# A change to a kernel

A Trainium2 kernel in Tile. Each change is traced through the code before it is run; then its result is given, and at the end why.

## The kernel

This version passes the check below. Parts that the changes do not touch are left out, as marked.

~~~python
from contextlib import ExitStack
import concourse.bass as bass
import concourse.tile as tile
from concourse import mybir
from concourse._compat import with_exitstack
from concourse.masks import make_identity
F32 = mybir.dt.float32
AF = mybir.ActivationFunctionType
ALU = mybir.AluOpType
AX = mybir.AxisListType
PSUM = bass.MemoryType.PSUM
DRAM = bass.MemoryType.DRAM
P = 128
B, HW, C = 4, 64, 128
L = HW * HW
CH = 512
NCH = L // CH
RPC = CH // HW
# ... lines 19 to 32 stand in the diff
    return slice(t * P, (t + 1) * P)
def backwards(ap):
    *outer, (step, n) = ap.ap
    return bass.AP(ap.tensor, ap.offset + step * (n - 1), [*outer, [-step, n]])
def layer_norm(nc, ps, work, mean_of, x, out, eps):
    n = len(x)
    mean = ps.tile([P, CH], F32, tag="mm", name="ln_mean")
    for i in range(n):
        nc.tensor.matmul(mean, mean_of, x[i], start=i == 0, stop=i == n - 1)
    centred = work.tile([P, n, CH], F32, tag="ln_c", name="ln_centred")
    for i in range(n):
        nc.vector.tensor_sub(centred[:, i, :], x[i], mean)
    square = work.tile([P, n, CH], F32, tag="ln_s", name="ln_square")
    nc.scalar.activation(square, centred, AF.Square)
    var = ps.tile([P, CH], F32, tag="mm", name="ln_var")
# ... lines 48 to 50 left out
    nc.scalar.activation(sd, var, AF.Sqrt, bias=eps)
    nc.vector.reciprocal(sd, sd)
    for i in range(n):
        nc.vector.tensor_mul(out[i], centred[:, i, :], sd)
class Norms:
    def __init__(self, nc, cst, ident, channels, banks=4):
        self.nc, self.banks = nc, banks
        self.mean_of = constant(nc, cst, 1.0 / channels, "norm_mean", (P, P))
        self.mean_at = constant(nc, cst, 0.0, "norm_mean_at", (P, NCH // 4, 32))
        self.row = cst.tile([P, NCH // 4, P], F32, name="norm_row")
        for a in range(NCH // 4):
            nc.vector.memset(self.mean_at[:, a, a : a + 1], 1.0 / channels)
            for g in range(4):
                rows = slice(32 * g, 32 * g + 32)
                at = 32 * g + a
                nc.vector.tensor_copy(
                    self.row[rows, a, :], ident[rows, at : at + 1].to_broadcast([32, P])
                )
    def begin(self, ps, bufs):
        return ps.tile([P, CH], F32, tag="norm", name="norm_var", bufs=bufs)
    def centre(self, ps, work, var, a, xs, centred):
        nc, n = self.nc, len(xs[0])
        square = work.tile([P, 4, n, CH], F32, tag="norm_s", name="norm_square")
        for g in range(4):
            mean = ps.tile([P, CH], F32, tag="mm", name="norm_mean_ps", bufs=self.banks)
            for i in range(n):
                nc.tensor.matmul(mean, self.mean_of, xs[g][i], start=i == 0, stop=i == n - 1)
            for i in range(n):
                nc.vector.tensor_sub(centred[g][i], xs[g][i], mean)
                nc.scalar.activation(square[:, g, i, :], centred[g][i], AF.Square)
        for i in range(n):
            for g in range(4):
                nc.tensor.matmul(
# ... lines 84 to 87 left out
                    stop=a == NCH // 4 - 1 and i == n - 1,
                )
    def end(self, work, var, eps):
        r = work.tile([P, CH], F32, tag="norm_r", name="norm_r")
        self.nc.scalar.activation(r, var, AF.Sqrt, bias=eps)
        self.nc.vector.reciprocal(r, r)
        return r
    def scale(self, ps, r, a, centred):
        nc = self.nc
        step = 4 if self.banks > 3 else 2
        for first in range(0, 4, step):
            each = {}
            for g in range(first, first + step):
                rows = slice(32 * g, 32 * g + 32)
                each[g] = ps.tile([P, CH], F32, tag="mm", name="norm_each", bufs=self.banks)
                nc.tensor.matmul(each[g], self.row[rows, a, :], r[rows], start=True, stop=True)
            for g in each:
                for c in centred[g]:
                    nc.vector.tensor_mul(c, c, each[g])
def constant(nc, pool, value, name, shape=(P, 1)):
    t = pool.tile(list(shape), F32, name=name, tag=name)
    nc.vector.memset(t, value)
    return t
def loaded(nc, pool, src, name):
    t = pool.tile(list(src.shape), F32, name=name, tag=name)
# ... lines 113 to 115 left out
def attention(ctx, tc, a, x1):
    nc = tc.nc
    flag = ctx.enter_context(tc.tile_pool(name="at_f", bufs=1)).tile(
# ... lines 119 to 124 left out
def attention_of_small(ctx, tc, a, x1, flag):
    nc = tc.nc
    cst = ctx.enter_context(tc.tile_pool(name="at_c", bufs=1))
    NJ = L // P
# ... lines 129 to 131 left out
    ident = cst.tile([P, P], F32, name="ident")
# ... lines 133 to 144 left out
    largest = cst.tile([P, 3, B], F32, name="largest")
    dram = ctx.enter_context(tc.tile_pool(name="at_d", bufs=1, space=DRAM))
    def centred(b, big, work, ps):
        ln = big.tile([P, L], F32, tag="ln", name=f"ln_{b}")
        var = norms.begin(ps, 1)
        for n in range(NCH // 4):
            xs = []
            for c in range(4 * n, 4 * n + 4):
                x = work.tile([P, CH], F32, tag="x", name="x", bufs=8)
                nc.sync.dma_start(x, a["x"][:, b * L + c * CH : b * L + (c + 1) * CH])
                xs.append([x])
            norms.centre(ps, work, var, n, xs, [[ln[:, chunk(4 * n + g)]] for g in range(4)])
        return ln, norms.end(work, var, eps6)
# ... lines 158 to 161 left out
        sums = work.tile([P, 2, NCH], F32, tag="sums", name="sums")
# ... lines 163 to 195 left out
    def attend(stream, work, ps):
# ... lines 197 to 201 left out
        def scores(tag, size):
# ... lines 203 to 223 left out
            at = 0
# ... lines 225 to 252 left out
                nc.vector.tensor_add(total, chunk_state["first"], w)
# ... lines 254 to 277 left out
        def projected(slot, chunk_state):
# ... lines 279 to 291 left out
        turn = 0
        while ready or to_count or to_divide or to_project or later or not state["over"]:
# ... lines 294 to 297 left out
            if counting or (to_project and ending):
                slot = ps.tile([P, 3, CH], F32, tag="sb", name="sb")
                after = []
                if counting:
                    _, chunk_state, t, total = to_count.pop(0)
# ... lines 303 to 314 left out
            for tile_done in done:
                if added(*tile_done):
                    chunk_state, t, _ = tile_done
# ... lines 318 to 325 left out
    with (
        tc.tile_pool(name="ap_b", bufs=2) as big,
        tc.tile_pool(name="ap_w", bufs=2) as work,
        tc.tile_pool(name="ap_p", bufs=2, space=PSUM) as ps,
    ):
# ... lines 331 to 339 left out
        bound = cst.tile([P, 1], F32, name="bound")
# ... lines 341 to 346 left out
    with (
        tc.tile_pool(name="aa_b", bufs=2) as big,
        tc.tile_pool(name="aa_w", bufs=2) as work,
        tc.tile_pool(name="aa_p", bufs=1, space=PSUM) as ps,
        tc.manual_schedule(),
    ):
        def load(b):
            got = []
            for name, d in zip("qkv", kept[b]):
                t = big.tile(list(d.shape), F32, tag=name, name=f"{name}_at_{b}")
                nc.sync.dma_start(t, d)
                got.append(t)
            return got
# ... lines 360 to 369 left out
def attention_of_any(ctx, tc, a, x1):
    nc = tc.nc
    cst = ctx.enter_context(tc.tile_pool(name="at_c", bufs=1))
    big = ctx.enter_context(tc.tile_pool(name="at_b", bufs=2))
    work = ctx.enter_context(tc.tile_pool(name="at_w", bufs=2))
    dram = ctx.enter_context(tc.tile_pool(name="at_d", bufs=2, space=DRAM))
    ps = ctx.enter_context(tc.tile_pool(name="at_p", bufs=2, space=PSUM))
    ident = cst.tile([P, P], F32, name="ident")
# ... lines 378 to 385 left out
    NJ = L // P
    def load(b):
        x = big.tile([P, L], F32, tag="x", name=f"x_{b}")
        nc.sync.dma_start(x, a["x"][:, b * L : (b + 1) * L])
        ln = big.tile([P, L], F32, tag="ln", name=f"ln_{b}", bufs=1)
        for c in range(NCH):
            layer_norm(nc, ps, work, mean_of, [x[:, chunk(c)]], [ln[:, chunk(c)]], eps6)
        return x, ln
# ... lines 394 to 401 left out
            sums = work.tile([P, NCH], F32, tag="sums", name="sums")
            for c in range(NCH):
                pt = ps.tile([P, CH], F32, tag="mm", name="qk_ps")
# ... lines 405 to 425 left out
            pt = ps.tile([P, 8, 2, DH], F32, tag="mm", name="v_ps")
# ... lines 427 to 436 left out
    def attend(b, p, x, q, k, v):
        part = work.tile([P, 2, NJ, NCH], F32, tag="part", name="part", bufs=1)
# ... lines 439 to 451 left out
        nc.vector.tensor_reduce(top, part, AX.X, ALU.max, negate=True)
        for i in range(2):
            pt = ps.tile([P, CH], F32, tag="mm", name="top_ps")
# ... lines 455 to 498 left out
            pt = ps.tile([P, CH], F32, tag="mm", name="o_ps")
# ... lines 500 to 523 left out
def rnn(ctx, tc, a, x1, x2):
    nc = tc.nc
    cst = ctx.enter_context(tc.tile_pool(name="rn_c", bufs=1))
    ident = cst.tile([P, P], F32, name="ident")
# ... lines 528 to 531 left out
    half = constant(nc, cst, 0.5, "half")
# ... lines 533 to 538 left out
    work = ctx.enter_context(tc.tile_pool(name="rn_w", bufs=2))
# ... lines 540 to 552 left out
    with tc.tile_pool(name="rn_p", bufs=2, space=PSUM) as ps:
        pt = ps.tile([P, CH], F32, tag="one", name="guess_ps", bufs=1)
# ... lines 555 to 557 left out
        for c in range(NCH):
            for b in range(B):
                nc.scalar.activation(
# ... lines 561 to 563 left out
                    bias=guess,
                )
            for sweep in range(SWEEPS):
                for b in range(B):
# ... lines 568 to 578 left out
                    nc.vector.tensor_reduce(
                        moved[:, c * B + b : c * B + b + 1],
                        change,
                        AX.X,
# ... lines 583 to 589 left out
        most = cst.tile([P, 1], F32, name="most")
        nc.vector.reduce_max(most, moved, axis=AX.X)
        pt = ps.tile([P, CH], F32, tag="one", name="most_ps", bufs=1)
        nc.tensor.matmul(pt[0:1, :P], most, ident, start=True, stop=True)
        far = cst.tile([1, 1], F32, name="far")
        nc.vector.reduce_max(far, pt[0:1, :P], axis=AX.X)
        flag = cst.tile([1, 1], mybir.dt.int32, name="flag")
        nc.vector.tensor_scalar(flag, far, SETTLED, None, ALU.is_gt)
    with tc.If(nc.values_load(flag) > 0):
        one_by_one(tc, ident, vt, z, y, x1, x2)
def rnn_inputs(ctx, tc, a, x1, ident, eps5, z, stats):
    nc = tc.nc
    cst = ctx.enter_context(tc.tile_pool(name="ri_c", bufs=1))
    work = ctx.enter_context(tc.tile_pool(name="ri_w", bufs=2))
    ps = ctx.enter_context(tc.tile_pool(name="ri_p", bufs=2, space=PSUM))
    norms = Norms(nc, cst, ident, C)
    w_ffn = loaded(nc, cst, a["w_ffn"], "w_ffn")
    def centred(b):
        ln = work.tile([P, L], F32, tag="ln", name="ln_o")
        var = norms.begin(ps, 2)
        for n in range(NCH // 4):
            xs = []
            for c in range(4 * n, 4 * n + 4):
                x = work.tile([P, CH], F32, tag="x", name="x_wx", bufs=8)
                nc.sync.dma_start(x, x1[b][:, chunk(c)])
                xs.append([x])
            norms.centre(ps, work, var, n, xs, [[ln[:, chunk(4 * n + g)]] for g in range(4)])
        return ln, norms.end(work, var, eps5)
    ahead = centred(0)
    for b in range(B):
        ln, r = ahead
        if b + 1 < B:
            ahead = centred(b + 1)
        for c in range(NCH):
            if c % 4 == 0:
                norms.scale(ps, r, c // 4, [[ln[:, chunk(c + g)]] for g in range(4)])
            pt = ps.tile([P, CH], F32, tag="wx", name="wx_ps")
            nc.tensor.matmul(pt, w_ffn, ln[:, chunk(c)], start=True, stop=True)
            nc.scalar.copy(z[:, b, chunk(c)], pt)
            nc.vector.bn_stats(stats[:, b * NCH + c, :], z[:, b, chunk(c)])
def one_by_one(tc, ident, vt, z, y, x1, x2):
    nc = tc.nc
    with (
        tc.tile_pool(name="ob_w", bufs=2) as work,
        tc.tile_pool(name="ob_p", bufs=3, space=PSUM) as ps,
    ):
        steps = CH // B
        seq = z.rearrange("p b t -> p t b")
        done = y.rearrange("p b t -> p t b")
        for c in range(L // steps):
            pt = ps.tile([P, steps, B], F32, tag="step", name="step")
# ... lines 641 to 656 left out
                    skip_group_check=True,
                )
                nc.scalar.activation(done[:, t + 1, :], pt[:, s, :], AF.Sigmoid)
        for b in range(B):
            for c in range(NCH):
                x = work.tile([P, CH], F32, tag="x", name="x_one")
                nc.sync.dma_start(x, x1[b][:, chunk(c)])
                nc.vector.tensor_add(x, x, y[:, b, 1 + c * CH : 1 + (c + 1) * CH])
# ... lines 665 to 670 stand in the diff
            [dram.tile([P, ND, LP], F32, tag=f"{name}{b}{o}", name=f"{name}_{b}_{o}") for o in "rc"]
            for b in range(B)
        ]
    us, ys = stored("u"), stored("y")
    gates = [
        [dram.tile([P, ND, CH], F32, tag=f"z{b}{c}", name=f"z_{b}_{c}") for c in range(NCH)]
# ... lines 677 to 683 stand in the diff
    nc = tc.nc
    cst = ctx.enter_context(tc.tile_pool(name="si_c", bufs=1))
    big = ctx.enter_context(tc.tile_pool(name="si_b", bufs=1))
    work = ctx.enter_context(tc.tile_pool(name="si_w", bufs=2))
    ps = ctx.enter_context(tc.tile_pool(name="si_p", bufs=3, space=PSUM))
    ident = cst.tile([P, P], F32, name="ident")
    make_identity(nc, ident)
    norms = Norms(nc, cst, ident, C, banks=3)
    eps6 = constant(nc, cst, 1e-6, "eps6")
    w_in = loaded(nc, cst, a["w_in"], "w_in")
    w_conv = loaded(nc, cst, a["w_conv"], "w_conv")
    zeros = constant(nc, cst, 0.0, "zeros", (P, LP - L))
# ... lines 696 to 700 left out
    for i in range(4):
        rows = slice(32 * i, 32 * i + 32)
# ... lines 703 to 708 left out
    def centred(b):
        ln = big.tile([P, L], F32, tag="ln", name=f"ln_{b}", bufs=2)
        var = norms.begin(ps, 1)
        for n in range(NCH // 4):
            xs = []
            for c in range(4 * n, 4 * n + 4):
                x = work.tile([P, CH], F32, tag="x", name="x", bufs=6)
                nc.sync.dma_start(x, x2[b][:, chunk(c)])
                xs.append([x])
            yield
            yield
            norms.centre(ps, work, var, n, xs, [[ln[:, chunk(4 * n + g)]] for g in range(4)])
            yield
            yield
        centres[b] = ln, norms.end(work, var, eps6)
    def projected(b):
        ln, r = centres[b]
        xin = xins[b] = big.tile([P, ND, L], F32, tag="xin", name=f"xin_{b}", bufs=2)
        for c in range(NCH):
            if c % 4 == 0:
                norms.scale(ps, r, c // 4, [[ln[:, chunk(c + g)]] for g in range(4)])
            z = work.tile([P, ND, CH], F32, tag="z", name="z")
            for h in range(2 * ND):
                pt = ps.tile([P, CH], F32, tag="mm", name="in_ps")
# ... lines 733 to 736 left out
                    nc.vector.tensor_copy(xin[:, h, chunk(c)], pt)
                else:
                    nc.scalar.activation(z[:, h - ND, :], pt, AF.Silu)
            nc.sync.dma_start(gates[b][c], z)
            yield
    def convolved(b):
        for h in range(ND):
# ... lines 744 to 750 stand in the diff
                    pt = ps.tile([P, 4, CH], F32, tag="conv", name="conv_ps", bufs=1)
                    pt = [pt[:, r, :] for r in range(4)]
                for n, (dy, dx) in enumerate(taps):
                    left, right = max(0, -dx), min(HW, HW - dx)
                    for i in range(4):
                        first = (c0 + i) * RPC
                        top, end = max(first, -dy), min(first + RPC, HW - dy)
                        for r in range(4):
                            rows = slice(32 * r, 32 * r + 32)
                            to = pt[r][32 * i : 32 * i + 32, :].rearrange("p (h w) -> p h w", w=HW)
                            nc.tensor.matmul(
                                to[:, top - first : end - first, left:right],
                                diag[rows, h, 3 * (dy + 1) + dx + 1, :],
                                image[rows, top + dy : end + dy, left + dx : right + dx],
                                start=n == 0,
                                stop=n == len(taps) - 1,
                            )
                for r in range(4):
                    for i in range(4):
                        rows = slice(32 * i, 32 * i + 32)
                        nc.scalar.activation(
                            u[32 * r : 32 * r + 32, chunk(c0 + i)],
                            pt[r][rows, :],
                            AF.Silu,
                            bias=b_conv[rows, h, r : r + 1],
                        )
                yield
            by_columns = big.tile([P, L], F32, tag="uc", name=f"uc_{b}", bufs=2)
            nc.gpsimd.tensor_copy(
                by_columns.rearrange("p (w h) -> p w h", w=HW),
                u.rearrange("p (h w) -> p w h", w=HW),
            )
            for o, t in enumerate((u, by_columns)):
# ... lines 784 to 798 stand in the diff
        for other in others:
# ... lines 800 to 813 stand in the diff
    RINGS = 12, 4, 12
    C_RING = 9
    SKIP = CH - LANE
    ident = cst.tile([P, P], F32, name="ident")
    make_identity(nc, ident)
    ident32 = cst.tile([P, 32], F32, name="ident32")
    fold = cst.tile([P, HALF], F32, name="fold")
    for i in range(4):
        rows = slice(32 * i, 32 * i + 32)
        nc.vector.tensor_copy(ident32[rows], ident[rows, rows])
    for i in range(2):
        rows = slice(HALF * i, HALF * i + HALF)
        nc.vector.tensor_copy(fold[rows], ident[rows, rows])
    w_x = loaded(nc, cst, a["w_x"], "w_x")
    w_dt = cst.tile([P, K, P], F32, name="w_dt")
    one = cst.tile([P, 1], F32, name="one")
    nc.vector.reduce_sum(one, ident[:, R : R + 1 + DT_ROWS[1] : DT_ROWS[1]], axis=AX.X)
    for h, row in enumerate(DT_ROWS):
# ... lines 832 to 834 left out
    nc.scalar.activation(na, na, AF.Exp)
    nc.vector.tensor_scalar_mul(na, na, -1.0)
    skip = cst.tile([P, ND], F32, name="skip")
    nc.vector.reduce_sum(skip, ds.rearrange("p k h -> p h k"), axis=AX.X)
    skips = cst.tile([P, ND, HALF], F32, name="skips")
    for h in range(ND):
        nc.vector.tensor_scalar_mul(skips[:, h], fold, skip[:, h : h + 1])
    decays = cst.tile([P, RINGS[0] * 2 * LANE + 1], F32, name="decays")
    nc.vector.memset(decays, 0.0)
    states = cst.tile([P, RINGS[1] * 2 * LANE], F32, name="states")
# ... lines 845 to 850 stand in the diff
        n = slots[id(ring)]
        if n % (3 * NB) == 0:
            return (t.pair[0].g % (n // NB) * NB + t.nth) * 2 * LANE
        return t.p % n * 2 * LANE
    def window_of(ring, rows, g, n, at, other):
        places = [slot_of(ring, g.tiles[g.v.blocks.index(i)]) + g.h * LANE for i in range(NB)]
        first = ring[rows, places[0] + n * (T + 1) + at :]
        of = bass.AP(
            ring.tensor, first.offset, [first.ap[0], [places[1] - places[0], NB], [1, T]]
# ... lines 860 to 888 stand in the diff
            nc.tensor.matmul(
# ... lines 890 to 896 stand in the diff
            v.c_rows.rearrange("i n t -> n i t"),
            xd[64 : 64 + N].rearrange("n (i t) -> n i t", i=NB),
# ... lines 899 to 933 stand in the diff
            part = b_rows[32 : 32 + N, i].rearrange("n i t -> n (i t)")
# ... lines 935 to 941 stand in the diff
                b_ps[:, i : i + 2]
                .rearrange("p s (n o) -> p (s n) o", o=1)
# ... lines 944 to 972 stand in the diff
            self.v, self.h, self.q, self.g = v, h, q, g
            self.start = NB * g + g % 2
            self.tiles = []
        def decay(self, n):
            v = self.v
            at = 4 * self.q + n
            scale = na[:, v.k, self.h, at : at + 1]
            to, dt = window_of(decays, slice(0, P), self, n, 1, v.dt[:, self.h])
            nc.scalar.activation(to, dt, AF.Exp, scale=scale)
    class Tile:
        def __init__(self, p, pair, nth):
            self.p, self.pair, self.nth = p, pair, nth
            self.v, self.q = pair[0].v, pair[0].q
            self.block = self.v.blocks[nth]
            self.c_at = p % C_RING * 4 * T
        def load(self):
            nc.sync.dma_start(
                c_ring[:, self.c_at : self.c_at + 4 * T],
                self.v.c_rows[self.block, 4 * self.q : 4 * self.q + 4, :]
                .rearrange("(o n) t -> o (n t)", o=1)
                .to_broadcast([P, 4 * T]),
            )
        def fill(self):
            self.db = ps.tile([P, 2 * CH], F32, tag="db", name="db")
# ... lines 997 to 1013 stand in the diff
                if y is not None:
                    rows = slice(32 * idle, 32 * idle + 32)
                    nc.tensor.matmul(
                        y[:, idle // 2, :P], zeros[rows], zeros[rows], start=False, stop=False
                    )
# ... lines 1019 to 1035 stand in the diff
                order(self.slot(states)),
                order(self.slot(decays, 1 if self.v.back else 0)),
                order(self.db[:, SKIP:][:, : 2 * LANE]),
                0.0,
                ALU.mult,
                ALU.add,
            )
        def carry_out(self):
            if self.nth == NB - 1:
                nc.scalar.copy(self.carry(), self.edge(self.slot(states), self.v.outof))
        def times_c(self):
            first = c_ring[:, self.c_at :]
            c = bass.AP(
                c_ring.tensor, first.offset, [first.ap[0], [0, ND], [T, 4], [1, T]]
            )
            h, to = (
                self.slot(ring).rearrange("p (l n t) -> p l n t", n=4, t=T + 1)[
                    :, :, :, self.v.data
                ]
                for ring in (states, products)
            )
            nc.gpsimd.tensor_mul(to, h, c)
    summed = [None]
    def sum_of(pair, n):
        v, q = pair[0].v, pair[0].q
        if q == 0 and n == 0:
            v.y = ps.tile([P, 2, CH], F32, tag="y", name="y", bufs=1)
            summed.append(v.y)
        for r in range(2):
            rows = slice(HALF * r, HALF * r + HALF)
            for h, g in enumerate(pair):
                y = v.y[HALF * h : HALF * h + HALF, r, :W]
                begins = q == 0 and n == 0
                ends = q == Q - 1 and n == 3
                of, to = window_of(products, rows, g, n, v.data.start, y)
                nc.tensor.matmul(to, ident[rows, rows], of, start=begins, stop=ends)
# ... lines 1072 to 1116 stand in the diff
        def projections(p):
            nth, turn = divmod(p + BEFORE, TILES)
            if turn == 0 and nth < len(todo):
                v = todo[nth]
                v.steps, v.starts = project(v), nth * TILES
                v.goes_on = next(v.steps)
                running.append(v)
            for v in list(running):
                while v.goes_on is not None and p - v.starts >= v.goes_on:
                    v.goes_on = next(v.steps, None)
# ... lines 1127 to 1158 stand in the diff
                if g in range(len(pairs)):
                    sum_of(pairs[g], n)
            w, turn = divmod(p - 13, TILES)
            if turn == 0 and w in range(len(todo)):
                add_other(todo[w])
        def finished(p):
            w, turn = divmod(p - 25, TILES)
            if turn == 0 and w in range(len(todo)):
                finish(todo[w])
        for p in range(-BEFORE, max(at) + 12):
            finished(p)
            if p + 1 in at:
                at[p + 1].fill()
                at[p + 1].carry_in()
            if p - 1 in at:
                at[p - 1].carry_out()
            if p in at:
                at[p].scan()
            sums(p)
            if p in at:
                at[p].times_c()
            if p + 6 in at:
                at[p + 6].load()
# ... lines 1182 to 1187 stand in the diff
    cst = ctx.enter_context(tc.tile_pool(name="so_c", bufs=1))
    work = ctx.enter_context(tc.tile_pool(name="so_w", bufs=2))
    ps = ctx.enter_context(tc.tile_pool(name="so_p", bufs=4, space=PSUM))
    ident = cst.tile([P, P], F32, name="ident")
    make_identity(nc, ident)
    norms = Norms(nc, cst, ident, D)
    eps5 = constant(nc, cst, 1e-5, "eps5")
    norm = loaded(nc, cst, a["norm"], "norm")
    w_out = loaded(nc, cst, a["w_out"], "w_out")
    def centred(b):
        by_columns = work.tile([P, ND, L], F32, tag="yc", name=f"yc_{b}", bufs=1)
        nc.sync.dma_start(by_columns, ys[b][1][:, :, :L])
        other = by_columns.rearrange("p d (w h) -> p d h w", w=HW)
        t = work.tile([P, ND, L], F32, tag="t", name=f"ln_y_{b}")
        var = norms.begin(ps, 2)
        for n in range(NCH // 4):
            yn = []
            for c in range(4 * n, 4 * n + 4):
                y = work.tile([P, ND, CH], F32, tag="y", name="y", bufs=5)
                nc.sync.dma_start(y, ys[b][0][:, :, chunk(c)])
                for h in range(ND):
                    rows = y[:, h].rearrange("p (h w) -> p h w", w=HW)
                    nc.vector.tensor_add(rows, rows, other[:, h, c * RPC : (c + 1) * RPC, :])
                yn.append([y[:, h] for h in range(ND)])
            norms.centre(
                ps,
                work,
                var,
                n,
                yn,
                [[t[:, h, chunk(4 * n + g)] for h in range(ND)] for g in range(4)],
            )
        return t, norms.end(work, var, eps5)
    ahead = centred(0)
    for b in range(B):
        ln, r = ahead
        if b + 1 < B:
            ahead = centred(b + 1)
        for c in range(NCH):
            t = ln[:, :, chunk(c)]
            if c % 4 == 0:
                norms.scale(
# ... lines 1230 to 1233 left out
            for h in range(ND):
                nc.scalar.activation(
# ... lines 1236 to 1238 left out
                    scale=norm[:, 0, h : h + 1],
                    bias=norm[:, 1, h : h + 1],
# ... lines 1241 to 1252 left out
def experts(ctx, tc, a, x3, out):
    nc = tc.nc
    cst = ctx.enter_context(tc.tile_pool(name="ex_c", bufs=1))
    big = ctx.enter_context(tc.tile_pool(name="ex_b", bufs=1))
    work = ctx.enter_context(tc.tile_pool(name="ex_w", bufs=2))
    ps = ctx.enter_context(tc.tile_pool(name="ex_p", bufs=4, space=PSUM))
    dram = ctx.enter_context(tc.tile_pool(name="ex_d", bufs=1, space=DRAM))
    ident = cst.tile([P, P], F32, name="ident")
    make_identity(nc, ident)
    norms = Norms(nc, cst, ident, C)
    eps5 = constant(nc, cst, 1e-5, "eps5")
# ... lines 1264 to 1267 left out
    short = ctx.enter_context(ExitStack())
    passing = short.enter_context(tc.tile_pool(name="ex_s", bufs=1))
# ... lines 1270 to 1272 left out
    for pair in range(B // 2):
# ... lines 1274 to 1293 left out
                pt = ps.tile([P, CH], F32, tag="mm", name="gate_ps")
# ... lines 1295 to 1298 left out
        nc.scalar.activation(logits, logits, AF.Exp, bias=t[:, 0:1], accum_out=t[:, 1:2])
# ... lines 1300 to 1315 left out
                pl = ps.tile([P, 4, P], F32, tag="mm", name="ln_t_ps")
# ... lines 1317 to 1331 left out
    G, AHEAD = 4, 6
# ... lines 1333 to 1336 left out
    def load(n):
        if n >= 2 * SETS:
            return
        s, layer = order_of_use[n]
        w = fetched.tile([P, G, HID], F32, tag="weights", name="weights")
        nc.sync.dma_start(w, a[f"w{layer + 1}"][:, G * s : G * s + G, :])
        weights[layer * SETS + s] = w
# ... lines 1344 to 1351 left out
        pt = ps.tile([P, HID], F32, tag="mm", name="h_ps")
# ... lines 1353 to 1363 left out
    def turned(s, h):
        pt = ps.tile([P, NHC, G, 32], F32, tag="mm", name="h_t_ps")
# ... lines 1366 to 1370 left out
        bias = b1[:, :, G * s : G * s + G].rearrange("p n (g o) -> p n g o", o=1)
# ... lines 1372 to 1400 left out
    for pair in range(B // 2):
# ... lines 1402 to 1408 left out
    for pair in range(B // 2):
# ... lines 1410 to 1413 left out
                po = ps.tile([P, CH], F32, tag="mm", name="scatter_ps")
# ... lines 1415 to 1423 left out
def model(tc, a, out):
    with tc.tile_pool(name="between", bufs=1, space=DRAM) as pool:
        def images(name):
# ... lines 1427 to 1434 left out
def laid_out(i):
# ... lines 1436 to 1439 left out
    def each_head(w):
        pair = heads_of(w)
# ... lines 1442 to 1448 left out
        for row in DT_ROWS:
            out[:, row : row + R] = w[:, :R]
        return out
    def turned(w):
# ... lines 1453 to 1507 left out
~~~

## The check

Each version is built for the chip and then run in the instruction-level simulator with its race detector on. The run must end, and the outputs must be finite and agree with the reference within bounds. A version can fail by a data race, a semaphore race, a deadlock, NaN or inf, wrong values, a read of memory that it has not written, or a refusal by the build. The simulator fills memory that was never written with NaN and refuses most reads of bytes that still belong to an earlier tile. Tile gives a tile its slot at its first write; tiles of one tag take their slots in the order in which the code first writes them, while other ready work may be reordered; a deadlock over slots is found when the kernel is built. The race detector takes semaphore waits and drains, with what follows from them, as order. Queue order serves between TensorE's matmuls and transposes, except in the row-tile case below; on another engine it does not order a compute instruction's write after an earlier compute instruction's read, whatever the distance. It also counts as data races, when nothing orders them, two engines on one PSUM bank and 32-partition quadrant, reads included; two matmuls from different row tiles of one tiling mode into one bank and quadrant; and two Pool instructions in which different Q7 cores both read or both write the same 16 partitions, the cores being counted from each operand's start partition. A wait on an engine's compute instruction covers its earlier compute instructions. Most reads of SBUF or PSUM bytes last written under another tensor's name are refused, padding included.

## Change 1, to the kernel above

~~~diff
--- before.py
+++ after.py
@@ -19,14 +19,16 @@
 HEADS, DH = 4, 32
 D, N, R, K = 256, 16, 8, 4
 ND = D // P
-NB, BLOCK = 4, 114
+NB, BLOCK = 4, 125
 DT_ROWS = 0, 96
-LP = -(-L // (NB * BLOCK)) * NB * BLOCK
+LP = -(-L // BLOCK) * BLOCK
 E, HID, TOPK = 64, 512, 8
 NHC = HID // P
 SWEEPS = 10
 SETTLED = 2.0**-19
 HIGH_SCORE = 64.0
+MOST = 20.0
+MOST_EXP = 4.0e8
 def chunk(c):
     return slice(c * CH, (c + 1) * CH)
 def tokens(t):
@@ -665,6 +667,7 @@
                 nc.sync.dma_start(x2[b][:, chunk(c)], x)
 @with_exitstack
 def selective_scan(ctx, tc, a, x2, x3):
+    nc = tc.nc
     dram = ctx.enter_context(tc.tile_pool(name="ss_d", bufs=1, space=DRAM))
     def stored(name):
         return [
@@ -677,7 +680,12 @@
         for b in range(B)
     ]
     scan_inputs(tc, a, x2, us, gates)
-    scans(tc, a, us, ys)
+    flag = ctx.enter_context(tc.tile_pool(name="ss_f", bufs=1)).tile(
+        [1, 1], mybir.dt.int32, name="flag"
+    )
+    scans(tc, a, us, ys, flag)
+    with tc.If(nc.values_load(flag) > 0):
+        scans(tc, a, us, ys, None)
     scan_outputs(tc, a, x2, ys, gates, x3)
 @with_exitstack
 def scan_inputs(ctx, tc, a, x2, us, gates):
@@ -744,7 +752,7 @@
             u = big.tile([P, L], F32, tag="u", name=f"u_{b}", bufs=2)
             image = xins[b][:, h, :].rearrange("p (h w) -> p h w", w=HW)
             for c0 in range(0, NCH, 4):
-                if b == B - 1 and c0:
+                if b == images[-1] and c0:
                     pt = [ps.tile([P, CH], F32, tag="mm", name="conv_ps") for _ in range(3)]
                     pt.append(ps.tile([P, CH], F32, tag="norm", name="conv_ps", bufs=1))
                 else:
@@ -784,15 +792,16 @@
                 nc.sync.dma_start(us[b][o][:, h, :L], t)
                 nc.sync.dma_start(us[b][o][:, h, L:], zeros)
     centres, xins = {}, {}
-    for _ in centred(0):
+    images = list(range(B))[::-1]
+    for _ in centred(images[0]):
         pass
-    for b in range(-1, B):
+    for nth in range(-1, B):
         others = [
-            step(n)
-            for step, n in ((projected, b + 1), (centred, b + 2))
+            step(images[n])
+            for step, n in ((projected, nth + 1), (centred, nth + 2))
             if n < B
         ]
-        for _ in convolved(b) if b >= 0 else range(ND * NCH // 4):
+        for _ in convolved(images[nth]) if nth >= 0 else range(ND * NCH // 4):
             for _ in range(2):
                 for other in others:
                     next(other, None)
@@ -800,14 +809,16 @@
             for _ in other:
                 pass
 @with_exitstack
-def scans(ctx, tc, a, us, ys):
+def scans(ctx, tc, a, us, ys, flag):
     nc = tc.nc
     cst = ctx.enter_context(tc.tile_pool(name="sc_c", bufs=1))
     work = ctx.enter_context(tc.tile_pool(name="sc_w", bufs=2))
     dram = ctx.enter_context(tc.tile_pool(name="sc_d", bufs=4, space=DRAM))
     ps = ctx.enter_context(tc.tile_pool(name="sc_p", bufs=2, space=PSUM))
     T, W, NS, Q = BLOCK, NB * BLOCK, 4, N // 4
-    NW = LP // W
+    JB = LP // T
+    NW = B * JB // NB
+    assert NW * NB == B * JB
     TILES = Q * NB
     HALF = P // 2
     LANE = 4 * (T + 1)
@@ -845,6 +856,11 @@
     products = cst.tile([P, RINGS[2] * 2 * LANE], F32, name="products")
     slots = {id(ring): n for ring, n in zip((decays, states, products), RINGS)}
     zeros = constant(nc, cst, 0.0, "zeros", (P, P))
+    carries = cst.tile([P, ND, Q, 4], F32, name="carries")
+    if flag is None:
+        most = constant(nc, cst, MOST, "most")
+    else:
+        largest = cst.tile([P, K * NW], F32, name="largest")
     c_ring = cst.tile([P, C_RING * 4 * T], F32, name="c_ring")
     mm = ps.tile([P, ND, CH], F32, tag="mm", name="mm", bufs=1)
     def slot_of(ring, t):
@@ -860,29 +876,49 @@
         )
         return of, other.rearrange("p (i t) -> p i t", i=NB)
     class Window:
-        def __init__(self, b, k, w):
-            self.b, self.k, self.w = b, k, w
-            self.tokens = slice(w * W, w * W + W)
+        def __init__(self, k, w):
+            self.k = k
             self.back = k >= 2
-            self.first = w == (NW - 1 if self.back else 0)
             self.blocks = list(range(NB))[:: -1 if self.back else 1]
+            begin = JB - 1 if self.back else 0
+            self.begins = [i for i in range(NB) if (w * NB + i) % JB == begin]
+            self.pieces = []
+            for b in range(B):
+                first, end = max(w * W, b * LP), min(w * W + W, (b + 1) * LP)
+                if first < end:
+                    self.pieces.append(
+                        (b, slice(first - b * LP, end - b * LP), slice(first - w * W, end - w * W))
+                    )
             self.data = slice(0, T) if self.back else slice(1, 1 + T)
             self.into = T if self.back else 0
             self.outof = 0 if self.back else T
         def order(self, ap):
             return backwards(ap) if self.back else ap
     quarters = [0, 32, 64, T - 32]
-    def split(of, to):
-        of = of.rearrange("p (i t) -> p i t", t=T)
-        return (
-            (of[:, :, :96].rearrange("p i (s t) -> p s i t", t=32), to[:, :3]),
-            (of[:, :, T - 32 :], to[:, 3]),
+    def row_group(block, s):
+        return (block + s // 2 * 2) % 4
+    def quartered(to, of, count):
+        yield (
+            to[:, :2],
+            bass.AP(of.tensor, of.offset, [of.ap[0], [32, 2], [T, count * NB], [1, 32]]),
         )
+        to = to.rearrange("p s (h i l) t -> p s h i (l t)", h=count, l=2)
+        for half in range(2):
+            at = (2 - 2 * half) * T + quarters[2]
+            yield (
+                to[:, 2:, :, half].rearrange("p s h (l t) -> p s h l t", l=2),
+                bass.AP(
+                    of.tensor,
+                    of.offset + at,
+                    [of.ap[0], [quarters[3] - quarters[2], 2], [W, count], [T, 2], [1, 32]],
+                ),
+            )
     def project(v):
         k = v.k
         yield -BEFORE
         v.u = work.tile([P, ND, W], F32, tag="u", name="u", bufs=3)
-        nc.sync.dma_start(v.u, us[v.b][k % 2][:, :, v.tokens])
+        for b, of, to in v.pieces:
+            nc.sync.dma_start(v.u[:, :, to], us[b][k % 2][:, :, of])
         x_ps = mm[:, 0]
         for h, turn in enumerate((-33, -31)):
             yield turn
@@ -890,7 +926,7 @@
                 x_ps[:, :W], w_x[:, h, k, :], v.u[:, h, :], start=h == 0, stop=h == ND - 1
             )
         yield -30
-        xd = work.tile([P, W], F32, tag="xd", name="xd", bufs=2)
+        xd = work.tile([P, W], F32, tag="xd", name="xd", bufs=1)
         nc.scalar.activation(xd, x_ps[:, :W], AF.Identity, bias=one)
         v.c_rows = dram.tile([NB, N, T], F32, tag="c", name="c_rows")
         nc.sync.dma_start(
@@ -899,35 +935,39 @@
         )
         yield -29
         b_rows = work.tile([32 + N, NS, NB, 32], F32, tag="b_rows", name="b_rows", bufs=1)
-        for of, to in split(xd[32 : 32 + N], b_rows[32:]):
+        for to, of in quartered(b_rows[32:], xd[32 : 32 + N], 1):
             nc.scalar.copy(to, of)
-        yield -27
+        yield -23
         pts = mm[:, :, :W]
         for h, row in enumerate(DT_ROWS):
             rows = slice(row, row + R + 1)
             nc.tensor.matmul(pts[:, h], w_dt[rows, k, :], xd[rows], start=True, stop=True)
-        yield -26
+        yield -22
         e = work.tile([P, ND, W], F32, tag="e", name="e", bufs=1)
-        nc.scalar.activation(e, pts, AF.Abs)
-        yield -25
-        v.dt = work.tile([P, ND, W], F32, tag="dt", name="dt", bufs=3)
-        nc.scalar.activation(v.dt, pts, AF.Relu)
-        yield -24
         if v is todo[0]:
             nc.scalar.preload_act_table_set("natural_log_exp_and_others")
-        nc.scalar.activation(e, e, AF.Exp, scale=-1.0)
-        yield -22
-        log_dtu = work.tile([P, ND * NS * P], F32, tag="log", name="log_dtu", bufs=1)
-        log = log_dtu[:, : ND * W].rearrange("p (h t) -> p h t", h=ND)
-        nc.scalar.activation(log, e, AF.Copy, scale=-0.5, bias=1.0)
+        if flag is None:
+            nc.scalar.activation(e, pts, AF.Relu, scale=-1.0, bias=most)
+            nc.scalar.activation(e, e, AF.Exp, scale=-1.0, bias=most)
+        else:
+            nth = todo.index(v)
+            nc.scalar.activation(e, pts, AF.Exp, accum_out=largest[:, nth : nth + 1])
+        low = work.tile([P, ND * NS * P], F32, tag="low", name="low", bufs=1)
+        bound = low[:, : ND * W].rearrange("p (h t) -> p h t", h=ND)
+        nc.scalar.activation(bound, e, AF.Copy, scale=-0.5, bias=1.0)
         yield -21
+        nc.gpsimd.tensor_mul(bound, bound, e)
+        if flag is None:
+            for h in range(ND):
+                nc.vector.tensor_max(bound[:, h], pts[:, h], bound[:, h])
         nc.scalar.activation(pts, e, AF.Ln, bias=1.0)
-        nc.gpsimd.tensor_mul(log, log, e)
-        for h, turn in enumerate((-19, -18)):
+        yield -18
+        v.dt = work.tile([P, ND, W], F32, tag="dt", name="dt")
+        for h, turn in enumerate((-18, -17)):
             yield turn
-            nc.vector.tensor_max(log[:, h], pts[:, h], log[:, h])
-        yield -17
-        nc.gpsimd.tensor_add(v.dt, v.dt, log)
+            nc.vector.tensor_max(v.dt[:, h], pts[:, h], bound[:, h])
+        dtu = work.tile([P, ND, W], F32, tag="e", name="dtu", bufs=1)
+        nc.gpsimd.tensor_mul(dtu, v.dt, v.u)
         yield -15
         b_ps = mm[:, 1, : NS * N].rearrange("p (s n) -> p s n", s=NS)
         for i in range(NS):
@@ -935,7 +975,10 @@
             nc.tensor.transpose(b_ps[:, i, :], part, ident[32 : 32 + N, 32 : 32 + N])
         yield -14
         v.b_diag = work.tile([P, NS, N, 32], F32, tag="b_diag", name="b_diag")
-        for i, turn in ((0, -14), (2, -13)):
+        quarters_of = work.tile([P, ND * NS * P], F32, tag="low", name="dtu_q", bufs=1)
+        dtu_q = quarters_of.rearrange("p (s x t) -> p s x t", s=NS, t=32)
+        copies = list(quartered(dtu_q, dtu.rearrange("p h t -> p (h t)"), ND))
+        for turn, i, these in ((-14, 0, copies[:1]), (-13, 2, copies[1:])):
             yield turn
             nc.vector.tensor_mul(
                 v.b_diag[:, i : i + 2].rearrange("p s n t -> p (s n) t"),
@@ -944,29 +987,16 @@
                 .to_broadcast([P, 2 * N, 32]),
                 ident32.rearrange("p (o t) -> p o t", o=1).to_broadcast([P, 2 * N, 32]),
             )
-        yield -12
-        v.b_other = work.tile([P, NS, N, 32], F32, tag="b_other", name="b_other")
-        for r in range(2):
-            to, of = (slice(HALF * x, HALF * x + HALF) for x in (r, 1 - r))
-            nc.sync.dma_start(v.b_other[to], v.b_diag[of])
-        dtu = log_dtu.rearrange("p (s x t) -> p s x t", s=NS, t=32)
-        dt, u = (of.rearrange("p h t -> p (h t)") for of in (v.dt, v.u))
-        for (x, to), (y, _) in zip(split(dt, dtu), split(u, dtu)):
-            nc.gpsimd.tensor_mul(to, x, y)
-        yield -7
+            for to, of in these:
+                nc.scalar.copy(to, of)
+        yield -11
         v.dtu = work.tile([P, ND, NS, P], F32, tag="dtu_t", name="dtu_t")
         turned = mm.rearrange("p h (s d) -> p h s d", s=NS)
         for i in range(NS):
-            halves = dtu[:, i].rearrange("p x t -> p (x t)")
-            nc.tensor.transpose(turned[:, 0, i, :], halves[:, :P], ident)
-        for i in range(NS):
-            halves = dtu[:, i].rearrange("p x t -> p (x t)")
-            for r in range(2):
-                to, of = (slice(HALF * x, HALF * x + HALF) for x in (r, 1 - r))
-                nc.tensor.matmul(
-                    turned[to, 1, i, :], halves[:, P:][:, of], ident, start=True, stop=True
-                )
-        yield -5
+            halves = dtu_q[:, i].rearrange("p x t -> p (x t)")
+            for h in range(ND):
+                nc.tensor.transpose(turned[:, h, i, :], halves[:, h * P : (h + 1) * P], ident)
+        yield -10
         nc.scalar.copy(v.dtu, turned)
     class Group:
         def __init__(self, v, h, q, g):
@@ -997,17 +1027,17 @@
             y = summed[-1]
             idle = 2 if self.block % 2 else 1
             v = self.v
-            for s, quarter in enumerate(quarters):
+            for step in range(NS):
                 for h in range(ND):
-                    first = 32 * ((self.block + 2 * h) % 4)
+                    s = (step + 2 * h) % NS
+                    first = 32 * row_group(self.block, s)
                     rows = slice(first, first + 32)
                     bank = self.db[:, SKIP + h * LANE :][:, :LANE]
-                    at = v.data.start + quarter
-                    b = v.b_other if h else v.b_diag
+                    at = v.data.start + quarters[s]
                     nc.tensor.matmul(
                         bank.rearrange("p (n t) -> p n t", n=4)[:, :, at : at + 32],
                         v.dtu[rows, h, s, :],
-                        b[rows, s, 4 * self.q : 4 * self.q + 4, :],
+                        v.b_diag[rows, s, 4 * self.q : 4 * self.q + 4, :],
                         start=True,
                         stop=True,
                     )
@@ -1019,17 +1049,18 @@
         def edge(self, of, at):
             return of[:, : 2 * LANE].rearrange("p (h n t) -> p h n t", h=ND, t=T + 1)[:, :, :, at]
         def carry(self):
-            return self.v.carry[:, :, self.q, :]
+            return carries[:, :, self.q, :]
         def slot(self, ring, shift=0):
             at = slot_of(ring, self) + shift
             return ring[:, at : at + 2 * LANE]
         def carry_in(self):
-            if not self.nth:
-                begin(self.v)
-            nc.scalar.copy(
-                self.edge(self.db[:, SKIP:], self.v.into),
-                self.edge(at[self.p - 2].slot(states), self.v.outof) if self.nth else self.carry(),
-            )
+            if self.block in self.v.begins:
+                before = zeros[:, : 4 * ND].rearrange("p (h n) -> p h n", h=ND)
+            elif self.nth:
+                before = self.edge(at[self.p - 2].slot(states), self.v.outof)
+            else:
+                before = self.carry()
+            nc.scalar.copy(self.edge(self.db[:, SKIP:], self.v.into), before)
         def scan(self):
             order = self.v.order
             nc.vector.tensor_tensor_scan(
@@ -1072,45 +1103,36 @@
         if n == 3:
             summed.append(v.y if q < Q - 1 else None)
     def add_other(v):
-        if v.k == 1:
+        if v.k == 3:
             return
         for r in range(2):
             rows = slice(HALF * r, HALF * r + HALF)
             for h in range(ND):
                 nc.tensor.matmul(
                     v.y[HALF * h : HALF * h + HALF, r, :W],
-                    ident[rows, rows] if v.k else skips[rows, h, :],
-                    (v.other if v.k else v.u)[rows, h, :],
+                    skips[rows, h, :] if v.back else ident[rows, rows],
+                    (v.u if v.back else v.other)[rows, h, :],
                     start=False,
                     stop=False,
                 )
     def finish(v):
         v.sum = work.tile([P, ND, W], F32, tag="sum", name="sum")
         nc.scalar.copy(v.sum, v.y[:, :, :W])
-        nc.sync.dma_start(ys[v.b][v.k % 2][:, :, v.tokens], v.sum)
+        for b, of, to in v.pieces:
+            nc.sync.dma_start(ys[b][v.k % 2][:, :, of], v.sum[:, :, to])
     todo, pairs, at = [], [], {}
-    for b in range(B):
-        for k in range(K):
-            for w in list(range(NW))[:: -1 if k >= 2 else 1]:
-                v = Window(b, k, w)
-                todo.append(v)
-                for q in range(Q):
-                    pair = [Group(v, h, q, len(pairs)) for h in range(ND)]
-                    pairs.append(pair)
-                    for nth in range(NB):
-                        t = Tile(pair[0].start + 2 * nth, pair, nth)
-                        at[t.p] = t
-                        for g in pair:
-                            g.tiles.append(t)
-    def begin(v):
-        if hasattr(v, "carry"):
-            return
-        before = todo[todo.index(v) - 1]
-        if v.first:
-            v.carry = work.tile([P, ND, Q, 4], F32, tag="carry", name="carry")
-            nc.vector.memset(v.carry, 0.0)
-        else:
-            v.carry = before.carry
+    for k in (2, 3, 0, 1):
+        for w in list(range(NW))[:: -1 if k >= 2 else 1]:
+            v = Window(k, w)
+            todo.append(v)
+            for q in range(Q):
+                pair = [Group(v, h, q, len(pairs)) for h in range(ND)]
+                pairs.append(pair)
+                for nth in range(NB):
+                    t = Tile(pair[0].start + 2 * nth, pair, nth)
+                    at[t.p] = t
+                    for g in pair:
+                        g.tiles.append(t)
     BEFORE = 35
     with tc.manual_schedule():
         running = []
@@ -1127,32 +1149,36 @@
                 if v.goes_on is None:
                     running.remove(v)
         def decay(p):
-            for g, turns in exponentials.get(p % (2 * NB), ()):
-                g += p // (2 * NB) * 2
+            for g, which in exponentials.get(p % TILES, ()):
+                g += p // TILES * Q
                 if g in range(len(pairs)):
-                    for n in turns:
+                    for n in which:
                         pairs[g][n // 4].decay(n % 4)
         exponentials = {
             4: [(2, (0, 1, 2))],
             5: [(2, (3, 4, 5))],
             6: [(2, (6, 7))],
             7: [(3, (0, 1))],
-            0: [(1, (2, 3))],
-            1: [(1, (4, 5))],
-            2: [(1, (6,))],
-            3: [(1, (7,))],
+            8: [(3, (2, 3, 4))],
+            9: [(3, (5, 6, 7))],
+            12: [(4, (0, 1, 2))],
+            13: [(4, (3, 4, 5))],
+            14: [(4, (6, 7))],
+            15: [(5, (0, 1))],
+            0: [(1, (2, 3, 4))],
+            1: [(1, (5, 6, 7))],
         }
         def before(p):
             v = todo[(p + 4) // TILES] if (p + 4) % TILES == 0 and (p + 4) // TILES in range(len(todo)) else None
-            if v is not None and v.back:
+            if v is not None and not v.back:
                 v.other = work.tile([P, ND, W], F32, tag="sum", name="other")
-                of = ys[v.b][v.k % 2][:, :, v.tokens]
-                for h in range(ND):
-                    for r in range(2):
-                        nc.sync.dma_start(
-                            v.other[HALF * r : HALF * r + HALF, h, :],
-                            of[HALF * h : HALF * h + HALF, r, :],
-                        )
+                for b, of, to in v.pieces:
+                    for h in range(ND):
+                        for r in range(2):
+                            nc.sync.dma_start(
+                                v.other[HALF * r : HALF * r + HALF, h, to],
+                                ys[b][v.k % 2][HALF * h : HALF * h + HALF, r, of],
+                            )
         def sums(p):
             g, turn = divmod(p - 10, NB)
             for g, n in ((g, 0), (g, 1)) if turn == 0 else ((g, 2), (g, 3)) if turn == 2 else ():
@@ -1182,6 +1208,13 @@
             before(p)
             decay(p)
             projections(p)
+    if flag is not None:
+        high = cst.tile([P, 1], F32, name="high")
+        nc.vector.reduce_max(high, largest, axis=AX.X)
+        nc.tensor.matmul(mm[0:1, 0, :P], high, ident, start=True, stop=True)
+        far = cst.tile([1, 1], F32, name="far")
+        nc.vector.reduce_max(far, mm[0:1, 0, :P], axis=AX.X)
+        nc.vector.tensor_scalar(flag, far, MOST_EXP, None, ALU.is_gt)
 @with_exitstack
 def scan_outputs(ctx, tc, a, x2, ys, gates, x3):
     nc = tc.nc
~~~

### Trace

1. Hunks in order.
- `BLOCK` 125, `LP` = 33·125 = 4125; T = 125, W = 500, `LANE` = 504, `SKIP` = 8.
- `selective_scan`: `flag` tile, second `scans` under `tc.If`.
- `scan_inputs`: images reversed, `images[-1]` picks the last conv banks.
- `JB` = 33, `NW` = 4·33/4 = 33; windows span images.
- New `carries`, `most`, `largest` [P, 132].
- `Window.pieces`, `begins`; `quartered` replaces `split`.
- `project`: u loaded in pieces, `xd` bufs 1, new softplus, tags "low", "e" reused, `b_other` removed, transposes into `mm`.
- `fill`: `row_group`, s rotated by h.
- `carry_in` reads `zeros`, the `states` edge of tile p − 2 or `carries`; `begin` removed.
- k order 2, 3, 0, 1; `add_other` and `before` swapped, `finish` stores in pieces; `exponentials` modulo 16; flag epilogue.

2. Sizes. `SKIP + 2*LANE` = 1016 ≤ 1024. Lane h = 0 covers `db` columns 8..511 (bank 0), h = 1 covers 512..1015 (bank 1). PSUM: `mm` 2, `db` 2×2, `y` 2 = 8 banks. SBUF per partition in bytes: decays 48388, states 16128, products 48384, c_ring 18000, small constants (ident, fold, skips, w_x, w_dt, zeros, largest) about 9000; work: u 12000, xd 2000, b_rows 2048, e 4000, low 4096, dt 8000, b_diag 16384, dtu_t 8192, sum 8000 = 64720. Total about 204600, against about 212992 usable, roughly 8 KiB under.

3. Pieces. Window 8 covers 4000..4499: image 0 tokens 4000..4124 into 0..124, image 1 tokens 0..374 into 125..499. Window 32 ends at 16500 = 4·4125. `zeros` is (P, 29) and fills `us[..][L:]`, so all of `v.u` is written. Forward begins: 33 = window 8 block 1, matching the piece. Backward: index 32 = window 8 block 0, 131 = window 32 block 3. Consistent.

4. `carries`. The first window of each k: backward w = 32, nth 0 is block 3, in `begins`, so zeros; forward w = 0, block 0, zeros. Later windows read `carries[q]`, written by `carry_out` of the previous window's nth 3 tile. Tile starts: 0, 5, 8, 13; q = 0 has p 0, 2, 4, 6; carry_out issues at p = 7, the next carry_in at p = 15. q = 1: out at 12, in at 20. Write precedes read. A window boundary that is also an image boundary takes zeros first.

5. `quartered`, B side. s = 0, 1: slot x holds block x. s = 2, 3: `(h i l)` with i = half; half 0 reads offset 2T + 64, blocks 2, 3 into slots 0, 1; half 1 reads blocks 0, 1 into slots 2, 3. So block b sits in slot (b + 2) % 4 for s ≥ 2, which equals `row_group`. Largest offset 250 + 64 + 29 + 125 + 31 = 499 < 500. For `dtu`, count 2: first copy [T, 8] covers both h since W = 4T; largest 32 + 875 + 31 = 938; second part largest 999. All 1024 columns of `dtu_q` are written.

6. Operand legality. Does the second copy fit ScalarE? Source: partition plus [29,2], [500,count], [125,2], [1,32], four free dims. The Trainium skill, SBUF — State Buffer, speaks of a 4-D tensor layout of step and count pairs; it does not state a per-instruction limit for a ScalarE copy. Destination: s step 256, h step 128, so (s h) merge, and (l t) merge; the source merges nothing when count = 2. With count = 1 one dim has size 1. The `dtu` copies keep four real free dims: an open refusal risk.

7. PSUM operands. `tensor_max(bound[:, h], pts[:, h], bound[:, h])` and `tensor_max(v.dt[:, h], pts[:, h], bound[:, h])` each have one PSUM input. In `project` GpSimd touches only `bound`, `e`, `dtu`, `v.dt`, `v.u`, all SBUF, all from partition 0, so cores match. `activation(pts, e, AF.Ln)` after the reads of `pts` is a tracked write-after-read.

8. Values. Fast path: e = exp(x), dt = max(ln(1+e), e − e²/2); the bound is below ln(1+e), so dt is softplus. Slow path: relu(20 − x), then exp(20 − that) = exp(min(x, 20)), and the max with x supplies x above 20. `largest` gets one column per window, 132 columns, all written; sums of 1000 exponentials stay under 4e8 for moderate x.

9. `fill` row tiles. Can two row tiles write one bank close together? Take block 0: step 0 gives h0 s0 rows 0, h1 s2 rows 64; step 1 the same; step 2 gives h0 s2 rows 64 into bank 0, h1 s0 rows 0 into bank 1; step 3 the same. Bank 0 thus gets row tile 0 at steps 0, 1 and row tile 2 at steps 2, 3, all 128 output partitions. Before the change bank 0 had one row tile, `block % 4`, for all s. The check counts two matmuls from different row tiles of one tiling mode into one bank and quadrant as a race, and queue order does not serve across row tiles.

10. What stands between step 1 and step 2? The indentation of `if y is not None:` is that of `for h`, so a zero matmul on rows `32*idle` into `y` follows each step. `idle` is 1 for even blocks (tiles 0, 2) and 2 for odd blocks (tiles 1, 3), so it is a third row tile in another bank; it carries no wait. The sequence h0 s1 (tile 0, bank 0), h1 s3 (tile 2, bank 1), idle, h0 s2 (tile 2, bank 0) has only queue order. The Trainium skill, PSUM — Partial Sum Buffer, says different row tiles cannot share a bank at once and software must synchronise them. Would Tile add a wait? All eight matmuls write the one tile `db`, and two TensorE instructions get queue order only. Columns: s1 covers 32..63, s2 64..95, s3 93..124, so s0/s1 and s2/s3 are disjoint, but the bank × quadrant rule ignores columns. A wait on a later TensorE instruction would cover it; all operands (`v.dtu`, `v.b_diag`) are ready before step 0, and no other engine acts between steps 1 and 2. Nothing orders the pair, from the first `fill` on.

11. Remaining places. s2 and s3 overlap in columns 93..95 on the same row tile with `start=True`, equal values. Tags: `dtu` takes "e" after `e`'s last read (Ln); `dtu_q` takes "low" after the maxes; "dt" with 2 slots is last read at turn 9 by group 3's decays, and the slot is rewritten at −18 + 32 = 14. k = 0 reads `ys[b][0]` written by k = 2, 33 windows earlier; k = 3 skips the add, k = 2 adds `skips`, once. `images` is defined before the generators run. `images[-1]` = 0 is convolved last, when "mm" and "norm" are free.

12. Weighing. A build refusal of the four-dim ScalarE copies would come first but is unproven. The row-tile change inside each `db` bank follows from printed lines and occurs on every schedule. The forecast is a PSUM bank race in `fill`.

Verdict before the run: it fails with a data race (chance of passing: 30 in 100).

### Result

The version failed with a data race.

~~~text
PsumBankConflict: PSUM bank conflict (core 0): PE WRITE(db_53728) and the earlier PE WRITE(db_53728) both use PSUM bank 2, partitions 0-31, and nothing orders them: the earlier instruction is PE instruction #12027 and engine PE is only synchronized with PE instructions through #12022. PSUM collision: two Tensor Engine matmuls from different row tiles (stationary operands at SBUF partitions 96 and 32, tiling mode 32x128) write the same PSUM bank quadrant (partitions 0-127 and 0-127) without ordering. The PE array runs different row tiles of one tiling mode concurrently; on trn2 this is NRT error 1004 (PSUM_COLLISION) at 4 or more fp32 columns per matmul and silently wrong sums at 1-2 columns.
Prior Instruction I-53731 :  PE Matmult out=[dt.float32@db_53728_set+40:[[1024, 128], [126, 4], [1, 32]]] in=[dt.float32@b_diag_53680_set+197120:[[2048, 32], [1, 128]], dt.float32@dtu_t_53695_set+98432:[[1024, 32], [1, 128]]] start_tensor_calc=True stop_tensor_calc=True tile_size=(32, 128) tile_position=(96, 0) 
Current Instruction I-53733 :  PE Matmult out=[dt.float32@db_53728_set+72:[[1024, 128], [126, 4], [1, 32]]] in=[dt.float32@b_diag_53680_set+66560:[[2048, 32], [1, 128]], dt.float32@dtu_t_53695_set+33024:[[1024, 32], [1, 128]]] start_tensor_calc=True stop_tensor_calc=True tile_size=(32, 128) tile_position=(32, 0) 
~~~

## Trying a fix

Steps 9 and 10 found this. In `db_53728` bank 2, offset 40 is `s` = 1 of block 3 from partition 96; offset 72 is `s` = 2 from partition 32, the row that `row_group` gives. Dropping the half rotation gives each block one row tile, without restoring `b_other`.

~~~diff
--- before.py
+++ after.py
@@ -896,20 +896,12 @@
             return backwards(ap) if self.back else ap
     quarters = [0, 32, 64, T - 32]
-    def row_group(block, s):
-        return (block + s // 2 * 2) % 4
     def quartered(to, of, count):
-        yield (
-            to[:, :2],
-            bass.AP(of.tensor, of.offset, [of.ap[0], [32, 2], [T, count * NB], [1, 32]]),
-        )
-        to = to.rearrange("p s (h i l) t -> p s h i (l t)", h=count, l=2)
-        for half in range(2):
-            at = (2 - 2 * half) * T + quarters[2]
+        for s in (0, 2):
             yield (
-                to[:, 2:, :, half].rearrange("p s h (l t) -> p s h l t", l=2),
+                to[:, s : s + 2],
                 bass.AP(
                     of.tensor,
-                    of.offset + at,
-                    [of.ap[0], [quarters[3] - quarters[2], 2], [W, count], [T, 2], [1, 32]],
+                    of.offset + quarters[s],
+                    [of.ap[0], [quarters[s + 1] - quarters[s], 2], [T, count * NB], [1, 32]],
                 ),
             )
@@ -1031,5 +1023,5 @@
                 for h in range(ND):
                     s = (step + 2 * h) % NS
-                    first = 32 * row_group(self.block, s)
+                    first = 32 * self.block
                     rows = slice(first, first + 32)
                     bank = self.db[:, SKIP + h * LANE :][:, :LANE]
~~~

Every matmul of one `fill` now reads rows `32 * self.block`, so neither `db` bank changes row tile inside a tile. `quartered` still writes all 1024 columns of `dtu_q`, block b in slot b for every quarter, and its largest source offsets stay 499 and 999. No space is added. The risk is a fault hidden behind this early one, in the reused tags, the pieces or the flag path; the walked turns give none. Chance of passing: 80 in 100.

The patched version passed the check.

The try's "Every matmul of one `fill` now reads rows `32 * self.block`" holds only for the matmuls into `db`: once `y` exists, the zero matmuls still read rows `32 * idle`, another row tile, and write `y`, in another bank. The run confirms that one row tile for the `db` writes of each `fill` clears the collision and that no other fault the check sees lay behind it; the patched version was not run on a chip. The patch cures the fault. It gives up the two lanes' separate row groups: h = 0 and h = 1 now read the same 32 rows, so their matmuls no longer sit on different row tiles. The rotation `s = (step + 2 * h) % NS` stays and no longer serves that.

## Why change 1 failed

The rule that decides is in the message and in the Trainium skill, "PSUM — Partial Sum Buffer": two row tiles of one tiling mode may not write one bank and quadrant unsynchronised. Each matmul here writes 4 × 32 = 128 fp32 columns, so a chip would be harmed too (not run). The original kernel was protected by `first = 32 * ((self.block + 2 * h) % 4)`, which does not depend on s.

The trace in hindsight. Step 9 found the row-tile change; step 10 showed nothing orders it.

Step 10, "a zero matmul … follows each step": not in the first `fill`, where `summed = [None]` makes `y` None; only one id lies between I-53731 and I-53733.

Step 11, "33 windows earlier": window w of k = 0 is at index 66 + w, that of k = 2 at 32 − w, so 34 + 2w windows earlier, 34 to 98.

The result settles step 6: the build accepted the four-dim ScalarE copies, which the patched version no longer has. Step 2's "about 9000" rested on unprinted shapes; the build found space. The first run stopped before it could test the values of step 8; the patched version's outputs agreed with the reference within bounds. That tests the slow path only if `flag` was above 0, which nothing printed shows.

To carry over. When a change alters which 32-partition slice feeds a row-tiled matmul, list row tile against PSUM bank for every matmul in the loop. Two row tiles of one tiling mode writing one bank and quadrant need a wait or an explicit drain, even at disjoint columns; otherwise give the writes one row tile, as the patch does, or separate banks or quadrants.
